# A change to a kernel

A Trainium2 kernel in Tile for eight cores. Each change is traced through the code before it is run; then its result is given, and at the end why.

## The inputs

From the reference program:

~~~python
kernel_name = 'mk_adaln_d2_jaxref_r8_6ee58f'
~~~

The reference program's inputs, by name, type and shape, before any split over the cores:

~~~text
L0_attn_x_bld: bfloat16 [32, 256, 128]
L0_attn_Wq: bfloat16 [128, 16, 64]
L0_attn_Wkv_down: bfloat16 [128, 32]
L0_attn_Wk_up: bfloat16 [32, 16, 64]
L0_attn_Wv_up: bfloat16 [32, 16, 64]
L0_attn_Wout: bfloat16 [16, 64, 128]
L0_ffn_sg_w: bfloat16 [256, 128]
L0_ffn_su_w: bfloat16 [256, 128]
L0_ffn_sd_w: bfloat16 [128, 256]
L0_ffn_router_w: bfloat16 [8, 128]
L0_ffn_routing_bias: bfloat16 [8]
L0_ffn_wg: bfloat16 [8, 256, 128]
L0_ffn_wu: bfloat16 [8, 256, 128]
L0_ffn_wd: bfloat16 [8, 128, 256]
L0_c: bfloat16 [32, 128]
L0_wmod: bfloat16 [128, 768]
L1_attn_W_z: bfloat16 [128, 128]
L1_attn_W_params: bfloat16 [96, 128]
L1_attn_conv_w: bfloat16 [128, 1, 4]
L1_attn_W_dt: bfloat16 [128, 64]
L1_attn_b_dt: bfloat16 [128]
L1_attn_A_log: bfloat16 [128, 16]
L1_attn_D: bfloat16 [128]
L1_attn_W_out: bfloat16 [128, 128]
L1_ffn_W_r: bfloat16 [128, 128]
L1_ffn_W_k: bfloat16 [128, 128]
L1_ffn_W_v: bfloat16 [128, 128]
L1_ffn_mu_r: bfloat16 [128]
L1_ffn_mu_k: bfloat16 [128]
L1_c: bfloat16 [32, 128]
L1_wmod: bfloat16 [128, 768]
~~~

## The kernel

This version passes the check below. Parts that the changes do not touch are left out, as marked.

~~~python
import numpy as np
import concourse.bass as bass
import concourse.tile as tile
from concourse import mybir
F32, F16, BF16 = mybir.dt.float32, mybir.dt.float16, mybir.dt.bfloat16
AF = mybir.ActivationFunctionType
ALU = mybir.AluOpType
AX = mybir.AxisListType
NB = 4
T = 256
NT = NB * T
ALL = [list(range(8))]
def input_shard_spec():
    b = ("core_a", "core_b", "hbm")
    return {
        "L0_attn_x_bld": (b, None, None),
        "L0_c": (b, None),
        "L1_c": (b, None),
    }
def kernel(tc, ins, outs):
    nc = tc.nc
    ins = {k: v[:] for k, v in ins.items()}
    out = outs[0][:]
    V, S, G, PE, SP = nc.vector, nc.scalar, nc.gpsimd, nc.tensor, nc.sync
    with tc.tile_pool(name="const", bufs=1) as cp, \
         tc.tile_pool(name="work", bufs=2) as wp, \
         tc.tile_pool(name="ps1", bufs=2, space=bass.MemoryType.PSUM) as p1, \
         tc.tile_pool(name="ps2", bufs=2, space=bass.MemoryType.PSUM) as p2, \
         tc.tile_pool(name="psa", bufs=2, space=bass.MemoryType.PSUM) as pa, \
         tc.tile_pool(name="dram", bufs=1, space=bass.MemoryType.DRAM) as dp:
        def ps1(dt=F32):
            return p1.tile([128, 512 if dt == F32 else 1024], dt, name="ps1", tag="ps1")
        def ps2(dt=F32):
            return p2.tile([128, 2, 512 if dt == F32 else 1024], dt, name="ps2", tag="ps2")
        def psa(dt=F32):
            return pa.tile([128, 512], dt, name="psa", tag="psa")
        def ct(shape, dt, name):
            return cp.tile(shape, dt, name=name)
        cT = ct([128, 8], BF16, "cT")
        xb = ct([128, 8, 128], BF16, "xb")
        xsrc = ins["L0_attn_x_bld"].rearrange("b (p t) d -> p b (t d)", t=2)
        xv = xb[:].rearrange("p (b t) d -> p b (t d)", t=2)
        with nc.allow_non_contiguous_dma(reason="tiny"):
            S.dma_start(out=cT[:, 0:4], in_=ins["L0_c"].rearrange("b d -> d b"))
            S.dma_start(out=cT[:, 4:8], in_=ins["L1_c"].rearrange("b d -> d b"))
        S.dma_start(out=xv[:, 0:2], in_=xsrc[:, 0:2])
# ... lines 47 to 49 left out
        G.dma_start(out=wmod[0][:], in_=ins["L0_wmod"])
        G.dma_start(out=wmod[1][:], in_=ins["L1_wmod"])
        wout = ct([128, 8, 128], BF16, "wout")
        G.dma_start(out=wout[:], in_=ins["L0_attn_Wout"].rearrange("(g two) k o -> (two k) g o", two=2))
        def tr(name, src, shape):
            t = ct(shape, BF16, name)
            SP.dma_start_transpose(out=t[:], in_=src)
            return t
# ... lines 58 to 62 left out
        rwT = ct([128, 8], BF16, "rwT")
        rbias = ct([128, 8], BF16, "rbias")
        cw = ct([128, 4], BF16, "cw")
        wdt = ct([128, 64], BF16, "wdt")
        vecs = ct([128, 4], BF16, "vecs")
# ... lines 68 to 88 left out
        wvvT = tr("wvvT", ins["L1_ffn_W_v"], [128, 128])
        idf = ct([128, 128], F32, "idf")
        V.memset(idf[:], 0.0)
        G.affine_select(out=idf[:], in_=idf[:], compare_op=ALU.not_equal, fill=1.0, base=0,
                        pattern=[[-1, 128]], channel_multiplier=1)
        idh = ct([128, 128], F16, "idh")
        V.memset(idh[:], 0.0)
        G.affine_select(out=idh[:], in_=idh[:], compare_op=ALU.not_equal, fill=1.0, base=0,
                        pattern=[[-1, 128]], channel_multiplier=1)
        ones32 = ct([128, 32], BF16, "ones32")
        V.memset(ones32[:], 1.0)
        mhalf = ct([128, 4], F32, "mhalf")
        V.memset(mhalf[:], -0.5)
        cf = ct([128, 8], F32, "cf")
        V.tensor_copy(out=cf[:], in_=cT[:])
        th = ct([128, 8], F32, "th")
        S.activation(out=th[:], in_=cf[:], func=AF.Exp, scale=-1.0)
        sc = ct([128, 8], F32, "sc")
        V.tensor_scalar_add(out=th[:], in0=th[:], scalar1=1.0)
        V.reciprocal(out=th[:], in_=th[:])
        V.tensor_tensor(out=sc[:], in0=cf[:], in1=th[:], op=ALU.mult)
        sc3 = ct([128, 2, 3, 4], BF16, "sc3")
# ... lines 111 to 122 left out
        V.reduce_sum(out=mod[:].rearrange("p l j b -> p (l j) b"), in_=pm[:, 0:144].rearrange("p (lj k b) -> p lj b k", k=3, b=4), axis=AX.X)
        modv = mod[:].rearrange("p l (h j) b -> p j (l h) b", j=3)
        V.tensor_scalar_add(out=modv[:, 1], in0=modv[:, 1], scalar1=1.0)
        sg = ct([128, 4, 4], F32, "sg")
        V.tensor_scalar(out=sg[:], in0=modv[:, 2], scalar1=0.0, scalar2=2.0, op0=ALU.is_ge, op1=ALU.mult)
        V.tensor_scalar_add(out=sg[:], in0=sg[:], scalar1=-1.0)
        V.tensor_tensor(out=modv[:, 2], in0=modv[:, 2], in1=sg[:], op=ALU.mult)
        V.tensor_scalar_max(out=modv[:, 2], in0=modv[:, 2], scalar1=0.25)
        V.tensor_tensor(out=modv[:, 2], in0=modv[:, 2], in1=sg[:], op=ALU.mult)
        gate = ct([128, 4, 4, 128], F32, "gate")
        gm = ct([128, 4, 4], F32, "gm")
        gscr = dp.tile([4, 4, 128], F32, name="gscr")
        V.tensor_copy(out=gm[:], in_=modv[:, 2])
        V.tensor_scalar_mul(out=gm[:, 3], in0=gm[:, 3], scalar1=0.5)
# ... lines 137 to 140 left out
        wqk = ct([128, 4, 128], F16, "wqk")
        pq = ps2()
# ... lines 143 to 147 left out
        S.mul(out=wqk[:].rearrange("p (a g) m -> p a (g m)", a=2), in_=pq[:, :, 0:256], mul=0.125)
        wkv4 = ct([128, 4, 32], BF16, "wkv4")
        V.tensor_copy(out=wkv4[:], in_=wkvd[:].unsqueeze(1).broadcast_to([128, 4, 32]))
        w2 = ct([128, 4, 128], F16, "w2")
        def make_w2():
            pw = ps2()
            for s_ in range(16):
                g, r = s_ // 4, s_ % 4
                o, j = 64 * (g // 2), (g % 2) * 4 + r
                PE.matmul(pw[32 * r:32 * r + 32, g // 2, (g % 2) * 128:(g % 2) * 128 + 128], lhsT=wvT[o:o + 64, j, :], rhs=wout[o:o + 64, j, :],
                          start=True, stop=True)
            S.copy(out=w2[:].rearrange("p (a g) m -> p a (g m)", a=2), in_=pw[:, :, 0:256])
# ... lines 160 to 162 left out
        def ln(gr, src, dt=F16, act=False, ps=ps1):
            mv = wp.tile([128, 4, 2], F32, name="mv", tag="mv")
            for t in range(4):
                st = wp.tile([128, 6], F32, name="st", tag="st", bufs=4)
                V.bn_stats(out=st[:], in_=src[:, 4 * gr + t, :])
                V.bn_aggr(out=mv[:, t, :], in_=st[:])
            rs = wp.tile([128, 4], F32, name="rs", tag="rs")
            if act:
                S.activation(out=rs[:], in_=mv[:, :, 1], func=AF.Ln, bias=epst[:, 0:1])
                S.activation(out=rs[:], in_=rs[:], func=AF.Exp, scale=-0.5)
            else:
                G.tensor_scalar(out=rs[:], in0=mv[:, :, 1], scalar1=1e-5, scalar2=None, op0=ALU.add)
                G.tensor_tensor(out=rs[:], in0=rs[:], in1=mhalf[:], op=ALU.pow)
            xn = wp.tile([128, 4, 128], dt, name="xn", tag="xn" + str(dt), bufs=1 if dt == F32 else 2)
            for t in range(4):
                V.tensor_scalar(out=xn[:, t, :], in0=src[:, 4 * gr + t, :], scalar1=mv[:, t, 0:1],
                                scalar2=rs[:, t:t + 1], op0=ALU.subtract, op1=ALU.mult)
            def trans():
                pt = ps(dt)
                for t in range(4):
                    PE.transpose(out=pt[:, t * 128:(t + 1) * 128], in_=xn[:, t, :],
                                 identity=(idf if dt == F32 else idh)[:])
                return pt[:, 0:512]
            return trans
        def nat(ap):
            return ap.rearrange("d (p t) -> d t p", t=2)
        def tp(ap):
            return ap.rearrange("d (t p) -> d t p", t=2)
        def resid(gr, gi, ps, src):
            tmp = wp.tile([128, 2, 2, 128], F32, name="tmp", tag="tmp", bufs=1)
            xs = x[:, 4 * gr:4 * gr + 4, :].rearrange("p (b t) d -> p b t d", t=2)
            V.tensor_tensor(out=tmp[:], in0=ps.rearrange("p (b t d) -> p b t d", b=2, t=2),
                            in1=gate[:, gi, 2 * gr:2 * gr + 2].unsqueeze(2).broadcast_to([128, 2, 2, 128]), op=ALU.mult)
            V.tensor_tensor(out=x[:, 4 * gr:4 * gr + 4, :], in0=src[:, 4 * gr:4 * gr + 4, :],
                            in1=tmp[:].rearrange("p b t d -> p (b t) d"), op=ALU.add)
        h1 = ct([128, NT], F16, "h1")
        qz = ct([128, 2, 8, 2, 256], BF16, "qz")
        qzv = qz[:].rearrange("p g r b d -> p (g r b d)").bitcast(F16).rearrange("p (k g c) -> p k g c", k=2, g=4)
        qT, zT = qzv[:, 0], qzv[:, 1]
        latT = ct([128, NT], F16, "latT")
        lat = ct([128, 8, 32], F16, "lat")
        def qk(gr):
            tr_ = ln(gr, xb, act=True)
            yield
            yield
            pt = tr_()
            yield
            for b in (2 * gr, 2 * gr + 1):
                c0 = b * T
                if gr:
                    V.tensor_scalar(out=nat(h1[:, c0:c0 + T]), in0=tp(pt[:, (b % 2) * T:(b % 2) * T + T]), scalar1=mod[:, 0, 1, b:b + 1],
                                    scalar2=mod[:, 0, 0, b:b + 1], op0=ALU.mult, op1=ALU.add)
                else:
                    S.activation(out=nat(h1[:, c0:c0 + T]), in_=tp(pt[:, (b % 2) * T:(b % 2) * T + T]), func=AF.Identity,
                                 scale=mod[:, 0, 1, b:b + 1], bias=mod[:, 0, 0, b:b + 1])
            yield
            c0 = gr * 512
            pl = ps1()
            PE.matmul(pl[:], lhsT=wkv4[:].rearrange("p a c -> p (a c)"), rhs=h1[:, c0:c0 + 512], start=True, stop=True)
            V.tensor_copy(out=latT[:, c0:c0 + 512], in_=pl[:])
            yield
            pl = ps1()
            for t in range(4):
                PE.matmul(pl[:, 32 * t:32 * t + 32], lhsT=h1[:, c0 + 128 * t:c0 + 128 * t + 128], rhs=wkvd[:],
                          start=True, stop=True)
            V.tensor_copy(out=lat[:, 4 * gr:4 * gr + 4, :].rearrange("p a c -> p (a c)"), in_=pl[:, 0:128])
            for g in range(4):
                yield
                pq = ps1()
                PE.matmul(pq[:], lhsT=wqk[:, g, :], rhs=h1[:, c0:c0 + 512], start=True, stop=True)
                V.tensor_copy(out=qT[:, g, c0:c0 + 512], in_=pq[:])
        po_of = {}
        marks = {}
        def attn_out(b):
            c0 = b * T
            gr = b // 2
            if b % 2 == 0:
                po_of[gr] = ps1()
            po = po_of[gr]
            for t in range(2):
                yield
                o = (b % 2) * 256 + t * 128
                for g in range(4):
                    PE.matmul(po[:, o:o + 128], lhsT=zT[:, g, c0 + t * 128:c0 + t * 128 + 128], rhs=w2[:, g, :],
                              start=(g == 0), stop=(g == 3))
            if b % 2:
                resid(gr, 0, po[:], xb)
        live = {}
        def attn_s(h):
            i, hh = h // 2, h % 2
            b, g = i // 4, i % 4
            c0 = b * T
            ps = ps2()
            for k in range(2):
                for j in range(2):
                    r = 32 * (hh * 2 + j)
                    if k == 0:
                        PE.matmul(ps[:, j, 0:256], lhsT=latT[r:r + 32, c0:c0 + 128], rhs=qT[r:r + 32, g, c0:c0 + T], start=True, stop=True)
                    else:
                        PE.matmul(ps[:, j, 256:384], lhsT=latT[r:r + 32, c0 + 128:c0 + 256], rhs=qT[r:r + 32, g, c0 + 128:c0 + T], start=True, stop=True)
            return ps
        def attn_e(h, ps):
            pp = wp.tile([128, 2, 512], BF16, name="pp", tag="pp", bufs=6)
            S.activation(out=pp[:, :, 0:384], in_=ps[:, :, 0:384], func=AF.Exp)
            dg = pp[:].rearrange("p j (k q) -> p j k q", q=256)[:, :, :, 0:128]
            marks["sel"] = G.affine_select(out=dg, in_=dg, compare_op=ALU.is_ge, fill=0.0, base=0,
                                           pattern=[[0, 2], [0, 2], [1, 128]], channel_multiplier=-1)
            live.setdefault(h // 2, []).append(pp)
        def attn_pv(i, k):
            b, g = i // 4, i % 4
            c0 = b * T
            if k == 0:
                live[i].append(psa())
            zd = live[i][2]
            for t in range(2):
                lh = lat[:, 2 * b + t, :] if k else ones32[:]
                for n in range(4):
                    r = 32 * n
                    src = live[i][n // 2][:, n % 2, 0:256] if t == 0 else live[i][n // 2][:, n % 2, 256:384]
                    PE.matmul(zd[r:r + 32, k * 256 + t * 128:k * 256 + 256], lhsT=lh, rhs=src, start=(t == 0), stop=(t == 1))
            if k == 0:
                rd = wp.tile([128, 256], F32, name="rd", tag="rd")
                live[i].append(rd)
                if i % 2:
                    V.reciprocal(out=rd[:], in_=zd[:, 0:256])
                else:
                    S.activation(out=rd[:], in_=zd[:, 0:256], func=AF.Ln)
                    S.activation(out=rd[:], in_=rd[:], func=AF.Exp, scale=-1.0)
            else:
                rd = live.pop(i)[3]
                marks["z"] = V.tensor_tensor(out=tp(zT[:, g, c0:c0 + T]), in0=nat(zd[:, 256:512]), in1=nat(rd[:]), op=ALU.mult)
        h2 = ct([128, NT], F16, "h2")
        wscr = dp.tile([2, 8, 512], F16, name="wscr")
        cscr = dp.tile([2, 16, 512], F16, name="cscr")
        cB = ct([128, 2, 16, 512], F16, "cB")
        rw32 = ct([128, 8], F32, "rw32")
        rb32 = ct([128, 8], F32, "rb32")
        NE = 9
        def router(gr):
            c0 = gr * 512
            tr_ = ln(gr, x, F32, act=(gr == 0))
            yield
            yield
            pt = tr_()
            yield
            h32 = wp.tile([128, 512], F32, name="h32", tag="h32", bufs=1)
            for b in (2 * gr, 2 * gr + 1):
                o = (b % 2) * T
                V.tensor_scalar(out=h32[:, o:o + T], in0=pt[:, o:o + T], scalar1=mod[:, 0, 4, b:b + 1], scalar2=mod[:, 0, 3, b:b + 1],
                                op0=ALU.mult, op1=ALU.add)
            G.tensor_copy(out=h2[:, c0:c0 + 512], in_=h32[:])
            yield
            pl = ps1()
            for t in range(4):
                PE.matmul(pl[:, t * 8:t * 8 + 8], lhsT=h32[:, t * 128:(t + 1) * 128], rhs=rw32[:], start=True, stop=True)
            yield
            lg = wp.tile([128, 4, 8], F32, name="lg", tag="lg")
            V.tensor_tensor(out=lg[:], in0=pl[:, 0:32].rearrange("p (t e) -> p t e", t=4),
                            in1=rb32[:].unsqueeze(1).broadcast_to([128, 4, 8]), op=ALU.add)
            pr = wp.tile([128, 4, 8], F32, name="pr", tag="pr")
            S.activation(out=pr[:], in_=lg[:], func=AF.Exp, scale=-1.0)
            m1 = wp.tile([128, 4], F32, name="m1", tag="m1")
            V.reduce_max(out=m1[:], in_=lg[:], axis=AX.X)
            l2 = wp.tile([128, 4, 8], F32, name="l2", tag="l2")
            fl = lambda a: a[:].rearrange("p a b -> p (a b)")
            bc = m1[:].unsqueeze(2).broadcast_to([128, 4, 8])
            V.tensor_tensor(out=l2[:], in0=lg[:], in1=bc, op=ALU.is_ge)
            V.scalar_tensor_tensor(out=fl(l2), in0=fl(l2), scalar=-1e30, in1=fl(lg), op0=ALU.mult, op1=ALU.add)
            V.reduce_max(out=m1[:], in_=l2[:], axis=AX.X)
            V.tensor_tensor(out=l2[:], in0=lg[:], in1=bc, op=ALU.is_ge)
            V.tensor_scalar_add(out=pr[:], in0=pr[:], scalar1=1.0)
            V.reciprocal(out=pr[:], in_=pr[:])
            V.tensor_tensor(out=pr[:], in0=pr[:], in1=l2[:], op=ALU.mult)
            V.reduce_sum(out=m1[:], in_=pr[:], axis=AX.X)
            V.reciprocal(out=m1[:], in_=m1[:])
            wt = wp.tile([128, 8, 4], F16, name="wt", tag="wt")
            V.tensor_tensor(out=wt[:].rearrange("p e t -> p t e"), in0=pr[:], in1=bc, op=ALU.mult)
            yield
            yield
            yield
            pw_ = ps1(F16)
            PE.transpose(out=pw_[0:32, 0:128], in_=wt[:].rearrange("p e t -> p (e t)"), identity=idh[:])
            wr = wp.tile([32, 128], F16, name="wr", tag="wr")
            V.tensor_copy(out=wr[:], in_=pw_[0:32, 0:128])
            SP.dma_start(out=wscr[gr].rearrange("e (t p) -> (e t) p", t=4), in_=wr[:])
            for q in range(4):
                SP.dma_start(out=cB[:, gr, 2 * q:2 * q + 2, :], in_=wscr[gr, 2 * q:2 * q + 2, :].partition_broadcast(128))
        def experts(gr):
            acc = psa()
            c0 = gr * 512
            hx = h2[:, c0:c0 + 512]
            W, sls, hes = {}, {}, {}
            def gate_up(e):
                if e == 0:
                    W[e] = sgT[:], suT[:], sdT[:], hx
                else:
                    o = (e - 1) * 256
                    xet = wp.tile([128, 512], F16, name="xe", tag="xe", bufs=3)
                    G.tensor_tensor(out=xet[:], in0=cB[:, gr, e - 1, :], in1=hx, op=ALU.mult)
                    W[e] = wgT[:, o:o + 256], wuT[:, o:o + 256], wdT[:, :, (e - 1) * 128:e * 128], xet[:]
                pg = ps2()
                sls[e] = wp.tile([128, 2, 512], F16, name="sl", tag="sl")
                for j in range(2):
                    PE.matmul(pg[:, j, :], lhsT=W[e][0][:, j * 128:(j + 1) * 128], rhs=hx, start=True, stop=True)
                marks["silu"] = S.activation(out=sls[e][:], in_=pg[:], func=AF.Silu)
            def up(e):
                hes[e] = wp.tile([128, 2, 512], F16, name="he", tag="he", bufs=3)
                for j in range(2):
                    pu = ps1()
                    marks["pe"] = PE.matmul(pu[:], lhsT=W[e][1][:, j * 128:(j + 1) * 128], rhs=W[e][3], start=True, stop=True)
                    marks["dve"] = V.tensor_tensor(out=hes[e][:, j, :], in0=pu[:], in1=sls[e][:, j, :], op=ALU.mult)
            def down(e):
                for t in range(4):
                    for j in range(2):
                        PE.matmul(acc[:, t * 128:(t + 1) * 128], lhsT=hes[e][:, j, t * 128:(t + 1) * 128], rhs=W[e][2][:, j, :],
                                  start=(e == 0 and t == 0 and j == 0), stop=(e == NE - 1 and j == 1), skip_group_check=True)
            gate_up(0)
            for e in range(NE):
                if e + 1 < NE:
                    gate_up(e + 1)
                up(e)
                if e:
                    down(e - 1)
                yield
            down(NE - 1)
            resid(gr, 1, acc[:], x)
        h3 = ct([128, NB, T + 3], F16, "h3")
        dcw = ct([128, 4, 128], F16, "dcw")
        wdtT = ct([64, 128], BF16, "wdtT")
        vf = ct([128, 4], F32, "vf")
        A = ct([128, 16], F32, "A")
        dgA = ct([128, 16, 128], BF16, "dgA")
        dgM = ct([128, 16, 128], BF16, "dgM")
        wrA = ct([128, 2, 128], F16, "wrA")
        wkA = ct([128, 2, 128], F16, "wkA")
        h4 = ct([128, NB, T + 1], F16, "h4")
        def ssm_consts():
            V.memset(h3[:, :, 0:3], 0.0)
            V.memset(h4[:, :, 0:1], 0.0)
            V.tensor_copy(out=rw32[:], in_=rwT[:])
            V.tensor_copy(out=rb32[:], in_=rbias[:])
            V.tensor_copy(out=vf[:], in_=vecs[:])
            idb = ct([128, 128], BF16, "idb")
            V.tensor_copy(out=idb[:], in_=idh[:])
            yield
            pt = ps1(BF16)
            PE.transpose(out=pt[0:64, 0:128], in_=wdt[:], identity=idb[:])
            V.tensor_copy(out=wdtT[:], in_=pt[0:64, 0:128])
            S.activation(out=A[:], in_=alog[:], func=AF.Exp)
            V.tensor_scalar_mul(out=A[:], in0=A[:], scalar1=-1.0)
            mk = ct([128, 16], F32, "mk")
            V.tensor_scalar(out=mk[:], in0=A[:], scalar1=-1e-5, scalar2=None, op0=ALU.is_gt)
            rA = ct([128, 16], F32, "rA")
            V.tensor_scalar_add(out=rA[:], in0=A[:], scalar1=1e-10)
            V.scalar_tensor_tensor(out=rA[:], in0=mk[:], scalar=-1.0, in1=rA[:], op0=ALU.mult, op1=ALU.add)
            V.reciprocal(out=rA[:], in_=rA[:])
            nm = ct([128, 16], F32, "nm")
            V.tensor_scalar(out=nm[:], in0=mk[:], scalar1=-1.0, scalar2=1.0, op0=ALU.mult, op1=ALU.add)
            V.tensor_tensor(out=rA[:], in0=rA[:], in1=nm[:], op=ALU.mult)
            omu = ct([128, 2], F32, "omu")
            V.tensor_scalar(out=omu[:], in0=vf[:, 2:4], scalar1=-1.0, scalar2=1.0, op0=ALU.mult, op1=ALU.add)
            yield
            bi = lambda n: idb[:].unsqueeze(1).broadcast_to([128, n, 128])
            bs = lambda v, n: v.unsqueeze(2).broadcast_to([128, n, 128])
            G.tensor_tensor(out=dcw[:], in0=bi(4), in1=bs(cw[:], 4), op=ALU.mult)
            yield
            for q in range(4):
                o = slice(4 * q, 4 * q + 4)
                G.tensor_tensor(out=dgA[:, o], in0=bi(4), in1=bs(rA[:, o], 4), op=ALU.mult)
                yield
                G.tensor_tensor(out=dgM[:, o], in0=bi(4), in1=bs(mk[:, o], 4), op=ALU.mult)
                yield
            for i, (wa, w) in enumerate(((wrA, wrT), (wkA, wkkT))):
                G.tensor_scalar(out=wa[:, 0, :], in0=w[:], scalar1=vf[:, 2 + i:3 + i], scalar2=0.0, op0=ALU.mult, op1=ALU.add)
                G.tensor_scalar(out=wa[:, 1, :], in0=w[:], scalar1=omu[:, i:i + 1], scalar2=0.0, op0=ALU.mult, op1=ALU.add)
                yield
        sz = ct([128, NT], F16, "sz")
        u = ct([128, NT], F16, "u")
        uS = ct([128, NB, T], F16, "uS")
        dtS = ct([128, NB, T], F32, "dtS")
        dtu = ct([128, NB, T], BF16, "dtu")
        ut = ct([64, NT], F16, "ut")
        cTs = ct([16, NT], F16, "cTs")
        def fl2(ap):
            return ap.rearrange("p b t -> p (b t)")
        def ssm_pre(gr, ps):
            c0 = gr * 512
            B = slice(2 * gr, 2 * gr + 2)
            tr_ = ln(gr, x, ps=ps)
            yield
            yield
            pt = tr_()
            yield
            for b in (2 * gr, 2 * gr + 1):
                o = (b % 2) * T
                S.activation(out=nat(h3[:, b, 3:]), in_=tp(pt[:, o:o + T]), func=AF.Identity, scale=mod[:, 1, 1, b:b + 1], bias=mod[:, 1, 0, b:b + 1])
            yield
            pc = ps()
            for k in range(4):
                PE.matmul(pc[:], lhsT=dcw[:, k, :], rhs=h3[:, B, k:k + T], start=(k == 0), stop=(k == 3))
            S.activation(out=u[:, c0:c0 + 512], in_=pc[:], func=AF.Silu)
            pp_ = ps()
            PE.matmul(pp_[0:64, :], lhsT=wpT[:, 0:64], rhs=h3[:, B, 3:], start=True, stop=True)
            V.tensor_copy(out=ut[:, c0:c0 + 512], in_=pp_[0:64, :])
            yield
            pz = ps()
            PE.matmul(pz[:], lhsT=wzT[:], rhs=h3[:, B, 3:], start=True, stop=True)
            S.activation(out=sz[:, c0:c0 + 512], in_=pz[:], func=AF.Silu)
            pd = ps()
            PE.matmul(pd[:], lhsT=wdtT[:], rhs=ut[:, c0:c0 + 512], start=True, stop=True)
            pdr = pd[:].rearrange("p (b t) -> p b t", b=2)
            S.activation(out=dtS[:, B, 1:], in_=pdr[:, :, 0:T - 1], func=AF.Softplus, bias=vf[:, 0:1])
            S.activation(out=dtS[:, B, 0:1], in_=pdr[:, :, 0:1], func=AF.Softplus, bias=vf[:, 0:1])
            u2 = u[:, c0:c0 + 512].rearrange("p (b t) -> p b t", b=2)
            V.tensor_copy(out=uS[:, B, 1:], in_=u2[:, :, 0:T - 1])
            V.tensor_copy(out=uS[:, B, 0:1], in_=u2[:, :, 0:1])
            G.tensor_tensor(out=dtu[:, B], in0=dtS[:, B], in1=uS[:, B], op=ALU.mult)
            yield
            pcT = ps()
            PE.matmul(pcT[0:16, :], lhsT=wpT[:, 80:96], rhs=h3[:, B, 3:], start=True, stop=True)
            V.tensor_copy(out=cTs[:, c0:c0 + 512], in_=pcT[0:16, :])
            SP.dma_start(out=cscr[gr], in_=cTs[:, c0:c0 + 512])
            for q in range(4):
                SP.dma_start(out=cB[:, gr, q * 4:q * 4 + 4, :], in_=cscr[gr, q * 4:q * 4 + 4, :].partition_broadcast(128))
            yield
        yg = ct([128, NT], F16, "yg")
        def ssm(gr):
            c0 = gr * 512
            B = slice(2 * gr, 2 * gr + 2)
# ... lines 492 to 494 left out
            def front(n):
                a = wp.tile([128, 2, T], F32, name="a", tag="a", bufs=4)
                S.activation(out=a[:], in_=dtS[:, B], func=AF.Exp, scale=A[:, n:n + 1])
                ee = wp.tile([128, 2, T], F16, name="ee", tag="ee", bufs=3)
                marks["act"] = S.activation(out=ee[:], in_=a[:], func=AF.Copy, bias=-1.0)
                fa = wp.tile([128, 2, T], F16, name="fa", tag="fa", bufs=3)
# ... lines 501 to 507 left out
            def back(n):
                a, pf = live2.pop(n)
                hs = wp.tile([128, 2, T], F16, name="hs", tag="hs", bufs=3)
# ... lines 511 to 513 left out
                hc = wp.tile([128, 2, T], F16, name="hc", tag="hc", bufs=3)
# ... lines 515 to 523 left out
            ysb = wp.tile([128, 512], F32, name="ysb", tag="ysb", bufs=1)
# ... lines 525 to 530 left out
        def tail(gr):
            c0 = gr * 512
            B = slice(2 * gr, 2 * gr + 2)
            po = ps1()
            for t in range(4):
                PE.matmul(po[:, t * 128:(t + 1) * 128], lhsT=yg[:, c0 + t * 128:c0 + t * 128 + 128], rhs=woT[:], start=True, stop=True)
            resid(gr, 2, po[:], x)
            yield
            tr_ = ln(gr, x)
            yield
            yield
            pt = tr_()
            yield
            for b in (2 * gr, 2 * gr + 1):
                o = (b % 2) * T
                S.activation(out=nat(h4[:, b, 1:]), in_=tp(pt[:, o:o + T]), func=AF.Identity, scale=mod[:, 1, 4, b:b + 1], bias=mod[:, 1, 3, b:b + 1])
            yield
            pk, pr_ = ps1(), ps1()
            for i in range(2):
                PE.matmul(pk[:], lhsT=wkA[:, i, :], rhs=h4[:, B, 1 - i:T + 1 - i], start=(i == 0), stop=(i == 1))
# ... lines 551 to 555 left out
            ka = wp.tile([128, 512], F16, name="ka", tag="ka", bufs=1)
            S.activation(out=ka[:], in_=pk[:], func=AF.Relu)
            k2 = wp.tile([128, 512], F16, name="k2", tag="k2", bufs=1)
# ... lines 559 to 561 left out
            tr_ = wp.tile([128, 512], F32, name="tr_", tag="tr_", bufs=1)
            S.activation(out=tr_[:], in_=pr_[:], func=AF.Tanh, scale=0.5)
            rg = wp.tile([128, 2, 2, 128], F32, name="rg", tag="rg", bufs=1)
# ... lines 565 to 577 left out
        def send(gr):
# ... lines 579 to 582 left out
            for b in range(2):
                SP.dma_start(out=out.rearrange("(r b) (p t) d -> b p r (t d)", b=NB, t=2)[2 * gr + b], in_=every[:, gr, :, b, :])
        def weave(main, filler=None, at=()):
            for i, _ in enumerate(main):
                if filler is not None and i in at:
                    next(filler, None)
            if filler is not None:
                for _ in filler:
                    pass
        def drain(g):
            for _ in g:
                pass
        ET = mybir.EngineType
        drain(qk(0))
        make_w2()
        fill = {h: [] for h in range(36)}
        def place(gen, hs):
            for h in hs:
                fill[h].append(gen)
        place(qk(1), range(1, 13))
        place(attn_out(0), range(10, 13))
        place(ssm_consts(), [12, 13, 14, 15, 16, 17, 18, 19, 20, 21, 22, 23, 24, 25])
        place(attn_out(1), range(18, 21))
        place(router(0), range(22, 34))
        place(attn_out(2), range(26, 29))
        with tc.manual_schedule(engines={ET.PE, ET.Activation}):
            pss = {0: attn_s(0), 1: attn_s(1)}
            for h in range(34):
                if h < 32:
                    attn_e(h, pss.pop(h))
                if h + 2 < 32:
                    pss[h + 2] = attn_s(h + 2)
                if h >= 2:
                    attn_pv(h // 2 - 1, h % 2)
                for gen in fill[h]:
                    next(gen, None)
            drain(attn_out(3))
        for gs in fill.values():
            for gen in gs:
                drain(gen)
        with tc.issue_after(marks["sel"].ins):
            for gr in range(2):
                G.memset(every[:, gr, 0, 0, 0:1], 0.0)
        ex0 = experts(0)
        rt1 = router(1)
        for i in range(12):
            next(rt1, None)
            if i in (3, 5, 7, 9, 11):
                next(ex0, None)
        drain(rt1)
        weave(ex0)
        weave(experts(1), ssm_pre(0, psa), at=(0, 1, 2, 3, 4, 5, 6))
        weave(ssm(0), ssm_pre(1, ps1), at=(0, 1, 2, 3, 4, 5, 6))
        weave(ssm(1), tail(0), at=(2, 3, 4, 5, 6, 8, 10))
        for _ in tail(1):
            pass
~~~

## The check

Each version is built for the chip and then run in the instruction-level simulator with its race detector on. The run must end, and the outputs must be finite and agree with the reference within bounds. A version can fail by a data race, a semaphore race, a deadlock, NaN or inf, wrong values, a read of memory that it has not written, or a refusal by the build. The simulator fills memory that was never written with NaN and refuses most reads of bytes that still belong to an earlier tile. Tile gives a tile its slot at its first write; tiles of one tag take their slots in the order in which the code first writes them, while other ready work may be reordered; a deadlock over slots is found when the kernel is built. The race detector takes semaphore waits and drains, with what follows from them, as order. Queue order serves between TensorE's matmuls and transposes, except in the row-tile case below; on another engine it does not order a compute instruction's write after an earlier compute instruction's read, whatever the distance. It also counts as data races, when nothing orders them, two engines on one PSUM bank and 32-partition quadrant, reads included; two matmuls from different row tiles of one tiling mode into one bank and quadrant; and two Pool instructions in which different Q7 cores both read or both write the same 16 partitions, the cores being counted from each operand's start partition. A wait on an engine's compute instruction covers its earlier compute instructions. Most reads of SBUF or PSUM bytes last written under another tensor's name are refused, padding included.

## Change 1, to the kernel above

~~~diff
--- before.py
+++ after.py
@@ -1,4 +1,4 @@
-import numpy as np
+import math
 import concourse.bass as bass
 import concourse.tile as tile
 from concourse import mybir
@@ -10,6 +10,7 @@
 T = 256
 NT = NB * T
 ALL = [list(range(8))]
+LIMIT = 75.0
 def input_shard_spec():
     b = ("core_a", "core_b", "hbm")
     return {
@@ -28,8 +29,13 @@
          tc.tile_pool(name="ps2", bufs=2, space=bass.MemoryType.PSUM) as p2, \
          tc.tile_pool(name="psa", bufs=2, space=bass.MemoryType.PSUM) as pa, \
          tc.tile_pool(name="dram", bufs=1, space=bass.MemoryType.DRAM) as dp:
+        p1state = {"n": 0, "only": None}
         def ps1(dt=F32):
-            return p1.tile([128, 512 if dt == F32 else 1024], dt, name="ps1", tag="ps1")
+            p1state["n"] += 1
+            tag = p1state["only"] or "AB" + str(p1state["n"] % 2)
+            return p1.tile([128, 512 if dt == F32 else 1024], dt, name="ps1", tag=tag, bufs=1)
+        def psden():
+            return p1.tile([128, 512], F32, name="psden", tag="AB1", bufs=1)
         def ps2(dt=F32):
             return p2.tile([128, 2, 512 if dt == F32 else 1024], dt, name="ps2", tag="ps2")
         def psa(dt=F32):
@@ -95,8 +101,25 @@
         V.memset(idh[:], 0.0)
         G.affine_select(out=idh[:], in_=idh[:], compare_op=ALU.not_equal, fill=1.0, base=0,
                         pattern=[[-1, 128]], channel_multiplier=1)
-        ones32 = ct([128, 32], BF16, "ones32")
-        V.memset(ones32[:], 1.0)
+        oh = ct([128, 4, 32], BF16, "oh")
+        V.memset(oh[:], 0.0)
+        V.memset(oh[:, 0, 8:32], 1.0)
+        for g in range(4):
+            V.memset(oh[:, g, g:g + 5:4], 1.0)
+        sel = ct([128, 4, 4, 32], BF16, "sel")
+        G.memset(sel[:], 0.0)
+        for o in (0, -4):
+            G.affine_select(out=sel[:], in_=sel[:], compare_op=ALU.not_equal, fill=1.0, base=o,
+                            pattern=[[-1, 4], [-32, 4], [0, 32]], channel_multiplier=1)
+        nlo = ct([128, 1], F32, "nlo")
+        nlo16 = ct([128, 4, 4], F32, "nlo16")
+        G.memset(nlo16[:], 0.0)
+        G.affine_select(out=nlo16[:], in_=nlo16[:], compare_op=ALU.not_equal, fill=1.0, base=0,
+                        pattern=[[-1, 4], [-32, 4]], channel_multiplier=1)
+        V.reduce_sum(out=nlo[:], in_=nlo16[:].rearrange("p a b -> p (a b)"), axis=AX.X)
+        V.tensor_scalar_add(out=nlo[:], in0=nlo[:], scalar1=-1.0)
+        ebase = ct([128, 8], F32, "ebase")
+        V.memset(ebase[:], math.e)
         mhalf = ct([128, 4], F32, "mhalf")
         V.memset(mhalf[:], -0.5)
         cf = ct([128, 8], F32, "cf")
@@ -204,7 +227,6 @@
         def qk(gr):
             tr_ = ln(gr, xb, act=True)
             yield
-            yield
             pt = tr_()
             yield
             for b in (2 * gr, 2 * gr + 1):
@@ -221,33 +243,39 @@
             PE.matmul(pl[:], lhsT=wkv4[:].rearrange("p a c -> p (a c)"), rhs=h1[:, c0:c0 + 512], start=True, stop=True)
             V.tensor_copy(out=latT[:, c0:c0 + 512], in_=pl[:])
             yield
+            pq = ps1()
+            PE.matmul(pq[:], lhsT=wqk[:, 0, :], rhs=h1[:, c0:c0 + 512], start=True, stop=True)
+            V.tensor_copy(out=qT[:, 0, c0:c0 + 512], in_=pq[:])
+            yield
             pl = ps1()
             for t in range(4):
                 PE.matmul(pl[:, 32 * t:32 * t + 32], lhsT=h1[:, c0 + 128 * t:c0 + 128 * t + 128], rhs=wkvd[:],
                           start=True, stop=True)
             V.tensor_copy(out=lat[:, 4 * gr:4 * gr + 4, :].rearrange("p a c -> p (a c)"), in_=pl[:, 0:128])
-            for g in range(4):
-                yield
+            yield
+            for g in range(1, 4):
                 pq = ps1()
                 PE.matmul(pq[:], lhsT=wqk[:, g, :], rhs=h1[:, c0:c0 + 512], start=True, stop=True)
                 V.tensor_copy(out=qT[:, g, c0:c0 + 512], in_=pq[:])
-        po_of = {}
+                yield
+            bound(gr)
+            yield
         marks = {}
         def attn_out(b):
             c0 = b * T
-            gr = b // 2
-            if b % 2 == 0:
-                po_of[gr] = ps1()
-            po = po_of[gr]
+            po = ps1()
             for t in range(2):
-                yield
-                o = (b % 2) * 256 + t * 128
                 for g in range(4):
-                    PE.matmul(po[:, o:o + 128], lhsT=zT[:, g, c0 + t * 128:c0 + t * 128 + 128], rhs=w2[:, g, :],
+                    PE.matmul(po[:, t * 128:t * 128 + 128], lhsT=zT[:, g, c0 + t * 128:c0 + t * 128 + 128], rhs=w2[:, g, :],
                               start=(g == 0), stop=(g == 3))
-            if b % 2:
-                resid(gr, 0, po[:], xb)
-        live = {}
+                if t == 0:
+                    yield
+            tmp = wp.tile([128, 2, 128], F32, name="tmpa", tag="tmp", bufs=1)
+            V.tensor_tensor(out=tmp[:], in0=po[:, 0:256].rearrange("p (t d) -> p t d", t=2),
+                            in1=gate[:, 0, b:b + 1].broadcast_to([128, 2, 128]), op=ALU.mult)
+            V.tensor_tensor(out=x[:, 2 * b:2 * b + 2, :], in0=xb[:, 2 * b:2 * b + 2, :], in1=tmp[:], op=ALU.add)
+            yield
+        live, zds, zus, dens = {}, {}, {}, {}
         def attn_s(h):
             i, hh = h // 2, h % 2
             b, g = i // 4, i % 4
@@ -270,33 +298,120 @@
             live.setdefault(h // 2, []).append(pp)
         def attn_pv(i, k):
             b, g = i // 4, i % 4
+            if k == 0:
+                if g == 0:
+                    dens[b] = psden()
+                ps, o = dens[b], 0
+            else:
+                if g % 2 == 0:
+                    zds[b] = psa()
+                ps, o = zds[b], (g % 2) * 256
+            for t in range(2):
+                for r in range(4):
+                    lh = lat[:, 2 * b + t, :] if k else oh[:, g, :]
+                    src = live[i][r // 2][:, r % 2, 0:256] if t == 0 else live[i][r // 2][:, r % 2, 256:384]
+                    if k:
+                        PE.matmul(ps[32 * r:32 * r + 32, o + t * 128:o + 256], lhsT=lh, rhs=src, start=(t == 0), stop=(t == 1))
+                    else:
+                        PE.matmul(ps[32 * r:32 * r + 32, t * 128:256], lhsT=lh, rhs=src, start=(g == 0 and t == 0), stop=(g == 3 and t == 1),
+                                  skip_group_check=True)
+            if k and g % 2:
+                zu = wp.tile([128, 2, 256], F32, name="zu", tag="zu", bufs=3)
+                V.tensor_copy(out=zu[:].rearrange("p a q -> p (a q)"), in_=ps[:])
+                zus[b, g // 2] = zu
+            if k:
+                live.pop(i)
+        def norm(b):
             c0 = b * T
-            if k == 0:
-                live[i].append(psa())
-            zd = live[i][2]
+            rd = wp.tile([128, 256], F32, name="rd", tag="rd", bufs=1)
+            S.activation(out=rd[:], in_=dens[b][:, 0:256], func=AF.Ln)
+            marks["rd"] = S.activation(out=rd[:], in_=rd[:], func=AF.Exp, scale=-1.0)
+            rh = wp.tile([128, 2, 256], BF16, name="rh", tag="rh", bufs=1)
+            V.tensor_copy(out=rh[:, 0], in_=rd[:])
+            V.scalar_tensor_tensor(out=rh[:, 1], in0=rh[:, 0], scalar=nlo[:, 0:1], in1=rd[:], op0=ALU.mult, op1=ALU.add)
+            yield
+            yield
+            yield
+            for a in range(2):
+                pr = ps1()
+                for g in range(2):
+                    PE.matmul(pr[:, g * 256:g * 256 + 256], lhsT=sel[:, 2 * a + g].rearrange("p r d -> p (r d)"), rhs=rh[:, 1], start=True, stop=True)
+                v = lambda ap: ap.rearrange("p g (q t) -> p g t q", t=2)
+                marks["z"] = V.tensor_tensor(out=zT[:, 2 * a:2 * a + 2, c0:c0 + T].rearrange("p g (t q) -> p g t q", t=2),
+                                             in0=v(zus[b, a][:]), in1=v(pr[:].rearrange("p (g q) -> p g q", g=2)), op=ALU.mult)
+                yield
+        blk = ct([128, 4], F32, "blk")
+        V.memset(blk[:], 1.0)
+        G.affine_select(out=blk[:], in_=blk[:], compare_op=ALU.is_ge, fill=0.0, base=0, pattern=[[-32, 4]], channel_multiplier=1)
+        G.affine_select(out=blk[:], in_=blk[:], compare_op=ALU.is_ge, fill=0.0, base=31, pattern=[[32, 4]], channel_multiplier=-1)
+        aq = ct([128, 2, 4, 2], F32, "aq")
+        l2m = ct([128, 8], F32, "l2m")
+        flag = ct([1, 1], mybir.dt.int32, "flag")
+        def bound(gr):
+            c0 = gr * 512
+            V.tensor_reduce(out=aq[:, gr], in_=qT[:, :, c0:c0 + 512].rearrange("p g (b t) -> p g b t", b=2), op=ALU.max, axis=AX.X,
+                            apply_absolute_value=True)
+            sq = wp.tile([128, 4, 32], F32, name="sq", tag="sq", bufs=1)
+            lt = lat[:, 4 * gr:4 * gr + 4, :]
+            V.tensor_tensor(out=sq[:], in0=lt, in1=lt, op=ALU.mult)
+            V.reduce_sum(out=l2m[:, 4 * gr:4 * gr + 4], in_=sq[:], axis=AX.X)
+        def bound_flag():
+            aqf = aq[:].rearrange("p a g b -> p (a g b)")
+            V.tensor_tensor(out=aqf, in0=aqf, in1=aqf, op=ALU.mult)
+            lm = ct([128, 1], F32, "lm")
+            V.reduce_max(out=lm[:], in_=l2m[:], axis=AX.X)
+            pb = ps1()
+            PE.matmul(pb[0:4, 0:16], lhsT=blk[:], rhs=aqf, start=True, stop=True)
+            qm = ct([4, 1], F32, "qm")
+            V.reduce_max(out=qm[:], in_=pb[0:4, 0:16], axis=AX.X)
+            pb = ps1()
+            PE.matmul(pb[0:1, 0:128], lhsT=lm[:], rhs=idf[:], start=True, stop=True)
+            PE.matmul(pb[0:1, 128:132], lhsT=qm[:], rhs=idf[0:4, 0:4], start=True, stop=True)
+            b2 = ct([1, 2], F32, "b2")
+            V.reduce_max(out=b2[:, 0:1], in_=pb[0:1, 0:128], axis=AX.X)
+            V.reduce_max(out=b2[:, 1:2], in_=pb[0:1, 128:132], axis=AX.X)
+            V.tensor_tensor(out=b2[:, 0:1], in0=b2[:, 0:1], in1=b2[:, 1:2], op=ALU.mult)
+            V.tensor_scalar(out=flag[:], in0=b2[:, 0:1], scalar1=LIMIT * LIMIT, scalar2=None, op0=ALU.is_le)
+        def slow_attn(b, g):
+            c0 = b * T
+            z = psa()
             for t in range(2):
-                lh = lat[:, 2 * b + t, :] if k else ones32[:]
-                for n in range(4):
-                    r = 32 * n
-                    src = live[i][n // 2][:, n % 2, 0:256] if t == 0 else live[i][n // 2][:, n % 2, 256:384]
-                    PE.matmul(zd[r:r + 32, k * 256 + t * 128:k * 256 + 256], lhsT=lh, rhs=src, start=(t == 0), stop=(t == 1))
-            if k == 0:
-                rd = wp.tile([128, 256], F32, name="rd", tag="rd")
-                live[i].append(rd)
-                if i % 2:
-                    V.reciprocal(out=rd[:], in_=zd[:, 0:256])
-                else:
-                    S.activation(out=rd[:], in_=zd[:, 0:256], func=AF.Ln)
-                    S.activation(out=rd[:], in_=rd[:], func=AF.Exp, scale=-1.0)
-            else:
-                rd = live.pop(i)[3]
-                marks["z"] = V.tensor_tensor(out=tp(zT[:, g, c0:c0 + T]), in0=nat(zd[:, 256:512]), in1=nat(rd[:]), op=ALU.mult)
+                n = 128 * (t + 1)
+                sb = wp.tile([128, 4, 256], F32, name="sb", tag="sb", bufs=1)
+                for a in range(2):
+                    ps = ps2()
+                    for j in range(2):
+                        r = 32 * (2 * a + j)
+                        PE.matmul(ps[:, j, 0:n], lhsT=qT[r:r + 32, g, c0 + 128 * t:c0 + 128 * t + 128], rhs=latT[r:r + 32, c0:c0 + n], start=True, stop=True)
+                    V.tensor_copy(out=sb[:, 2 * a:2 * a + 2, 0:n], in_=ps[:, :, 0:n])
+                dg = sb[:, :, 128 * t:128 * t + 128]
+                G.affine_select(out=dg, in_=dg, compare_op=ALU.is_ge, fill=-3e38, base=0, pattern=[[0, 4], [-1, 128]], channel_multiplier=1)
+                mx = wp.tile([128, 4], F32, name="mx", tag="mx", bufs=1)
+                V.reduce_max(out=mx[:], in_=sb[:, :, 0:n], axis=AX.X)
+                V.tensor_tensor(out=sb[:, :, 0:n], in0=sb[:, :, 0:n], in1=mx[:].unsqueeze(2).broadcast_to([128, 4, n]), op=ALU.subtract)
+                S.activation(out=sb[:, :, 0:n], in_=sb[:, :, 0:n], func=AF.Exp)
+                V.reduce_sum(out=mx[:], in_=sb[:, :, 0:n], axis=AX.X)
+                V.reciprocal(out=mx[:], in_=mx[:])
+                p16 = wp.tile([128, 4, 256], F16, name="p16", tag="sl")
+                V.tensor_tensor(out=p16[:, :, 0:n], in0=sb[:, :, 0:n], in1=mx[:].unsqueeze(2).broadcast_to([128, 4, n]), op=ALU.mult)
+                for k in range(t + 1):
+                    pt = ps1(F16)
+                    for r in range(4):
+                        PE.transpose(out=pt[:, r * 128:r * 128 + 128], in_=p16[:, r, k * 128:k * 128 + 128], identity=idh[:])
+                    pT = wp.tile([128, 512], F16, name="pT", tag="xe", bufs=3)
+                    V.tensor_copy(out=pT[:], in_=pt[:, 0:512])
+                    for r in range(4):
+                        PE.matmul(z[32 * r:32 * r + 32, 128 * t:128 * t + 128], lhsT=lat[:, 2 * b + k, :], rhs=pT[:, r * 128:r * 128 + 128],
+                                  start=(k == 0), stop=(k == t))
+            V.tensor_copy(out=tp(zT[:, g, c0:c0 + T]), in_=nat(z[:, 0:256]))
         h2 = ct([128, NT], F16, "h2")
         wscr = dp.tile([2, 8, 512], F16, name="wscr")
         cscr = dp.tile([2, 16, 512], F16, name="cscr")
         cB = ct([128, 2, 16, 512], F16, "cB")
         rw32 = ct([128, 8], F32, "rw32")
         rb32 = ct([128, 8], F32, "rb32")
+        V.tensor_copy(out=rw32[:], in_=rwT[:])
+        V.tensor_copy(out=rb32[:], in_=rbias[:])
         NE = 9
         def router(gr):
             c0 = gr * 512
@@ -310,7 +425,7 @@
                 o = (b % 2) * T
                 V.tensor_scalar(out=h32[:, o:o + T], in0=pt[:, o:o + T], scalar1=mod[:, 0, 4, b:b + 1], scalar2=mod[:, 0, 3, b:b + 1],
                                 op0=ALU.mult, op1=ALU.add)
-            G.tensor_copy(out=h2[:, c0:c0 + 512], in_=h32[:])
+            V.tensor_copy(out=h2[:, c0:c0 + 512], in_=h32[:])
             yield
             pl = ps1()
             for t in range(4):
@@ -319,24 +434,33 @@
             lg = wp.tile([128, 4, 8], F32, name="lg", tag="lg")
             V.tensor_tensor(out=lg[:], in0=pl[:, 0:32].rearrange("p (t e) -> p t e", t=4),
                             in1=rb32[:].unsqueeze(1).broadcast_to([128, 4, 8]), op=ALU.add)
-            pr = wp.tile([128, 4, 8], F32, name="pr", tag="pr")
-            S.activation(out=pr[:], in_=lg[:], func=AF.Exp, scale=-1.0)
-            m1 = wp.tile([128, 4], F32, name="m1", tag="m1")
-            V.reduce_max(out=m1[:], in_=lg[:], axis=AX.X)
+            m12 = wp.tile([128, 2, 4], F32, name="m12", tag="m12")
+            V.reduce_max(out=m12[:, 0], in_=lg[:], axis=AX.X)
+            ge1 = wp.tile([128, 4, 8], F32, name="ge1", tag="ge1")
             l2 = wp.tile([128, 4, 8], F32, name="l2", tag="l2")
             fl = lambda a: a[:].rearrange("p a b -> p (a b)")
-            bc = m1[:].unsqueeze(2).broadcast_to([128, 4, 8])
-            V.tensor_tensor(out=l2[:], in0=lg[:], in1=bc, op=ALU.is_ge)
-            V.scalar_tensor_tensor(out=fl(l2), in0=fl(l2), scalar=-1e30, in1=fl(lg), op0=ALU.mult, op1=ALU.add)
-            V.reduce_max(out=m1[:], in_=l2[:], axis=AX.X)
-            V.tensor_tensor(out=l2[:], in0=lg[:], in1=bc, op=ALU.is_ge)
-            V.tensor_scalar_add(out=pr[:], in0=pr[:], scalar1=1.0)
-            V.reciprocal(out=pr[:], in_=pr[:])
-            V.tensor_tensor(out=pr[:], in0=pr[:], in1=l2[:], op=ALU.mult)
-            V.reduce_sum(out=m1[:], in_=pr[:], axis=AX.X)
-            V.reciprocal(out=m1[:], in_=m1[:])
+            bc = lambda v: v.unsqueeze(2).broadcast_to([128, 4, 8])
+            V.tensor_tensor(out=ge1[:], in0=lg[:], in1=bc(m12[:, 0]), op=ALU.is_ge)
+            V.scalar_tensor_tensor(out=fl(l2), in0=fl(ge1), scalar=-1e30, in1=fl(lg), op0=ALU.mult, op1=ALU.add)
+            V.reduce_max(out=m12[:, 1], in_=l2[:], axis=AX.X)
+            V.tensor_tensor(out=l2[:], in0=l2[:], in1=bc(m12[:, 1]), op=ALU.is_ge)
+            m12f = m12[:].rearrange("p a b -> p (a b)")
+            V.tensor_scalar_mul(out=m12f, in0=m12f, scalar1=-1.0)
+            if gr == 0:
+                S.activation(out=m12f, in_=m12f, func=AF.Exp)
+            else:
+                G.tensor_tensor(out=m12f, in0=ebase[:], in1=m12f, op=ALU.pow)
+            V.tensor_scalar_add(out=m12f, in0=m12f, scalar1=1.0)
+            V.reciprocal(out=m12f, in_=m12f)
+            sm = wp.tile([128, 4], F32, name="sm", tag="sm")
+            V.tensor_tensor(out=sm[:], in0=m12[:, 0], in1=m12[:, 1], op=ALU.add)
+            V.reciprocal(out=sm[:], in_=sm[:])
+            V.tensor_tensor(out=m12[:], in0=m12[:], in1=sm[:].unsqueeze(1).broadcast_to([128, 2, 4]), op=ALU.mult)
+            V.tensor_tensor(out=ge1[:], in0=ge1[:], in1=bc(m12[:, 0]), op=ALU.mult)
+            V.tensor_tensor(out=l2[:], in0=l2[:], in1=bc(m12[:, 1]), op=ALU.mult)
             wt = wp.tile([128, 8, 4], F16, name="wt", tag="wt")
-            V.tensor_tensor(out=wt[:].rearrange("p e t -> p t e"), in0=pr[:], in1=bc, op=ALU.mult)
+            V.tensor_tensor(out=wt[:].rearrange("p e t -> p t e"), in0=ge1[:], in1=l2[:], op=ALU.add)
+            yield
             yield
             yield
             yield
@@ -347,6 +471,7 @@
             SP.dma_start(out=wscr[gr].rearrange("e (t p) -> (e t) p", t=4), in_=wr[:])
             for q in range(4):
                 SP.dma_start(out=cB[:, gr, 2 * q:2 * q + 2, :], in_=wscr[gr, 2 * q:2 * q + 2, :].partition_broadcast(128))
+            yield
         def experts(gr):
             acc = psa()
             c0 = gr * 512
@@ -399,15 +524,14 @@
         def ssm_consts():
             V.memset(h3[:, :, 0:3], 0.0)
             V.memset(h4[:, :, 0:1], 0.0)
-            V.tensor_copy(out=rw32[:], in_=rwT[:])
-            V.tensor_copy(out=rb32[:], in_=rbias[:])
-            V.tensor_copy(out=vf[:], in_=vecs[:])
             idb = ct([128, 128], BF16, "idb")
             V.tensor_copy(out=idb[:], in_=idh[:])
             yield
             pt = ps1(BF16)
             PE.transpose(out=pt[0:64, 0:128], in_=wdt[:], identity=idb[:])
             V.tensor_copy(out=wdtT[:], in_=pt[0:64, 0:128])
+            yield
+            V.tensor_copy(out=vf[:], in_=vecs[:])
             S.activation(out=A[:], in_=alog[:], func=AF.Exp)
             V.tensor_scalar_mul(out=A[:], in0=A[:], scalar1=-1.0)
             mk = ct([128, 16], F32, "mk")
@@ -421,7 +545,6 @@
             V.tensor_tensor(out=rA[:], in0=rA[:], in1=nm[:], op=ALU.mult)
             omu = ct([128, 2], F32, "omu")
             V.tensor_scalar(out=omu[:], in0=vf[:, 2:4], scalar1=-1.0, scalar2=1.0, op0=ALU.mult, op1=ALU.add)
-            yield
             bi = lambda n: idb[:].unsqueeze(1).broadcast_to([128, n, 128])
             bs = lambda v, n: v.unsqueeze(2).broadcast_to([128, n, 128])
             G.tensor_tensor(out=dcw[:], in0=bi(4), in1=bs(cw[:], 4), op=ALU.mult)
@@ -429,13 +552,11 @@
             for q in range(4):
                 o = slice(4 * q, 4 * q + 4)
                 G.tensor_tensor(out=dgA[:, o], in0=bi(4), in1=bs(rA[:, o], 4), op=ALU.mult)
-                yield
                 G.tensor_tensor(out=dgM[:, o], in0=bi(4), in1=bs(mk[:, o], 4), op=ALU.mult)
                 yield
             for i, (wa, w) in enumerate(((wrA, wrT), (wkA, wkkT))):
                 G.tensor_scalar(out=wa[:, 0, :], in0=w[:], scalar1=vf[:, 2 + i:3 + i], scalar2=0.0, op0=ALU.mult, op1=ALU.add)
                 G.tensor_scalar(out=wa[:, 1, :], in0=w[:], scalar1=omu[:, i:i + 1], scalar2=0.0, op0=ALU.mult, op1=ALU.add)
-                yield
         sz = ct([128, NT], F16, "sz")
         u = ct([128, NT], F16, "u")
         uS = ct([128, NB, T], F16, "uS")
@@ -450,9 +571,7 @@
             B = slice(2 * gr, 2 * gr + 2)
             tr_ = ln(gr, x, ps=ps)
             yield
-            yield
             pt = tr_()
-            yield
             for b in (2 * gr, 2 * gr + 1):
                 o = (b % 2) * T
                 S.activation(out=nat(h3[:, b, 3:]), in_=tp(pt[:, o:o + T]), func=AF.Identity, scale=mod[:, 1, 1, b:b + 1], bias=mod[:, 1, 0, b:b + 1])
@@ -538,9 +657,7 @@
             yield
             tr_ = ln(gr, x)
             yield
-            yield
             pt = tr_()
-            yield
             for b in (2 * gr, 2 * gr + 1):
                 o = (b % 2) * T
                 S.activation(out=nat(h4[:, b, 1:]), in_=tp(pt[:, o:o + T]), func=AF.Identity, scale=mod[:, 1, 4, b:b + 1], bias=mod[:, 1, 3, b:b + 1])
@@ -593,46 +710,63 @@
             for _ in g:
                 pass
         ET = mybir.EngineType
+        p1state["only"] = "AB0"
         drain(qk(0))
         make_w2()
-        fill = {h: [] for h in range(36)}
+        fill = {h: [] for h in range(40)}
         def place(gen, hs):
             for h in hs:
                 fill[h].append(gen)
-        place(qk(1), range(1, 13))
-        place(attn_out(0), range(10, 13))
-        place(ssm_consts(), [12, 13, 14, 15, 16, 17, 18, 19, 20, 21, 22, 23, 24, 25])
-        place(attn_out(1), range(18, 21))
-        place(router(0), range(22, 34))
-        place(attn_out(2), range(26, 29))
-        with tc.manual_schedule(engines={ET.PE, ET.Activation}):
+        def bflag():
+            bound_flag()
+            yield
+        norms = [norm(b) for b in range(NB)]
+        outs_ = [attn_out(b) for b in range(NB)]
+        rt0 = router(0)
+        place(qk(1), range(1, 12))
+        for b in range(3):
+            place(norms[b], range(8 * b + 10, 8 * b + 15))
+            place(outs_[b], range(8 * b + 15, 8 * b + 18))
+        place(bflag(), [19])
+        place(rt0, range(26, 34))
+        with tc.manual_schedule(engines={ET.PE}):
             pss = {0: attn_s(0), 1: attn_s(1)}
             for h in range(34):
                 if h < 32:
                     attn_e(h, pss.pop(h))
-                if h + 2 < 32:
-                    pss[h + 2] = attn_s(h + 2)
                 if h >= 2:
                     attn_pv(h // 2 - 1, h % 2)
                 for gen in fill[h]:
                     next(gen, None)
-            drain(attn_out(3))
-        for gs in fill.values():
-            for gen in gs:
-                drain(gen)
+                if h + 2 < 32:
+                    pss[h + 2] = attn_s(h + 2)
+            next(norms[3])
+            drain(rt0)
+            drain(norms[3])
+        fr = nc.values_load(flag[0:1, 0:1], min_val=0, max_val=1)
+        with tc.If(fr == 0):
+            for b in range(NB):
+                for g in range(4):
+                    slow_attn(b, g)
+            for b in range(3):
+                drain(attn_out(b))
+            drain(router(0))
+        p1state["only"] = None
+        drain(outs_[3])
         with tc.issue_after(marks["sel"].ins):
             for gr in range(2):
                 G.memset(every[:, gr, 0, 0, 0:1], 0.0)
+        sc_ = ssm_consts()
+        rt1 = router(1)
         ex0 = experts(0)
-        rt1 = router(1)
         for i in range(12):
             next(rt1, None)
-            if i in (3, 5, 7, 9, 11):
+            if i % 2:
                 next(ex0, None)
         drain(rt1)
-        weave(ex0)
-        weave(experts(1), ssm_pre(0, psa), at=(0, 1, 2, 3, 4, 5, 6))
-        weave(ssm(0), ssm_pre(1, ps1), at=(0, 1, 2, 3, 4, 5, 6))
-        weave(ssm(1), tail(0), at=(2, 3, 4, 5, 6, 8, 10))
+        weave(ex0, sc_, at=(0, 1, 2, 3, 4, 5, 6, 7, 8))
+        weave(experts(1), ssm_pre(0, psa), at=(1, 2, 3, 4, 5))
+        weave(ssm(0), ssm_pre(1, ps1), at=(1, 2, 3, 4, 5))
+        weave(ssm(1), tail(0), at=(2, 4, 6, 8, 10))
         for _ in tail(1):
             pass
~~~

### Trace

1. Hunks in order.
- Imports: `numpy` becomes `math`; `LIMIT` is added.
- `ps1`: tag `AB0`/`AB1`, one buffer each, or only the tag in `p1state["only"]`; `psden` is tied to `AB1`.
- Constants: `ones32` becomes `oh`, `sel`, `nlo`, `ebase`.
- `qk`: yields moved, `bound(gr)` added. `attn_out`: one PSUM tile per b.
- `attn_pv`: denominators of four g share one `psden` bank; numerators go through `zu`. `norm`, `bound_flag`, `slow_attn` are new.
- `router`: sigmoid of two maxima, `V` copy to `h2`. `rw32`/`rb32` copies move earlier.
- `ssm_consts`: yields moved and removed; `ssm_pre`, `tail`: yields removed.
- Schedule: only PE is manual; a `tc.If` fallback is added; weaves move.

2. PSUM space: `AB0` and `AB1` are 1 bank each, `ps2` 2×2, `psa` 2: 8 banks, as the memory has. SBUF grows by `zu` 6144 B, `sb` 4096 B, `sel` and `rh` 1024 B each and small tiles, less 1024 B of `rd`. `p16` is 4·256·2 = 2048 B, equal to `sl`; `pT` is 1024 B, equal to `xe`. The total cannot be formed, because several allocations are left out.

3. Are the denominators right? `oh[:, g]` has ones in columns g and g+4; g=0 also has 8 to 31. So partition 32r+g and 32r+g+4 gather head g of quadrant r, and rows 8–31 hold a positive g=0 sum, so Ln never sees 0. `start=(g == 0 and t == 0)` is issued once per quadrant r and covers columns 0:256. The Trainium skill's PSUM page says such a start clears the bank over the written quadrants only; the t=1 matmul then adds at 128:256, and g=1..3 add without start. No other tile takes AB1 meanwhile. Correct.

4. Numerators: g even uses columns 0:256 of `zds[b]`, g odd 256:512. The odd start clears bits, not data, and the even group is finished. `V.tensor_copy` reads the whole bank after both. Correct.

5. Can `dens[1]` overwrite `dens[0]` or deadlock? At h=10, `attn_pv(4, 0)` writes the new AB1 tile, while `norm(0)`, which reads `dens[0]`, follows in `fill[10]`. PE order is fixed, so that matmul waits for release of `dens[0]`. The release depends on the Ln, which needs only the matmuls up to h=8. Activation is no longer in `manual_schedule(engines={ET.PE})`, so Ln may go ahead of any blocked work. For b=1, Ln needs `rd` (one buffer), freed by `V` reads of `rd` for b=0, which need `rh`, free at first. For norm(1), `rh` waits for PE matmuls at h=13 and 14, earlier than h=18. No cycle.

6. Could AB0 deadlock during the manual part, with one buffer? The danger is a tile held over a yield while PE must write another. `qk(1)` holds `pt` from h=2 to h=3 with nobody else there; it ends by h=11. `norm(0)` uses `pr` at h=13 and 14, `attn_out(0)` holds `po` over h=15 and 16. `bflag` is at h=19, norm(1) at 21–22, out(1) at 23–24. Router(0): h=28 writes `pt`, h=30 `pl`; its wait steps are h=31–33, with `pw_` only in `drain(rt0)`. norm(2) uses h=29, 30; out(2) holds `po` over h=31 and 32, where rt0 issues no matmul. At h=29 `pr` waits for `V` reads of `pt`, traced later but on an engine that is not manual. At h=31 `po` waits for the read of `pl` likewise. It closes.

7. `zu` has three buffers: at h=13 `zus[0,0]`, `zus[0,1]` and `zus[1,0]` are live; `zus[1,1]` comes at h=17, after norm(0) ended at h=14. `ps2`: attn_s(h+2) follows attn_e(h), so two slots serve.

8. `norm` values: `nlo` is 0 at rows 32r+0..3 and −1 elsewhere, so `rh[:, 1]` holds the bf16 reciprocal in the low rows and its remainder in rows +4..7. `sel` is one at p=32r+g and 32r+g+4 for all 32 output columns, so `pr` is the sum of both parts. The z layout, `(q t)` in and `(t q)` out, equals the old `nat`/`tp`. One PSUM input per Vector instruction. Correct.

9. Bound: `aq` is filled by bound(0) and bound(1) (h=10), `l2m` likewise, `bflag` runs at h=19. `blk` marks p in 32r..32r+31. Norm products below 75 keep exp finite in bf16 and fp32. Two matmuls of K=128 and K=4 share a bank at quadrant 0; both start at row 0, so they are not two row tiles of one mode. The second start keeps the data.

10. Fallback: scores at j=0,1 go to separate banks of `ps2`, so row tiles do not meet. `p16` and `sb` are read only at columns 0:n they wrote. z writes column tiles per r, with t=1 starting after t=0 is complete. The block redoes attn_out(0..2) and router(0) from `xb`, so nothing accumulates twice; `drain(outs_[3])` follows on either branch. `rt0` and `norms[3]` are finished before the block, so no `work` or PSUM tile of theirs straddles it.

11. Router: `l2` is the second maximum, the two sigmoids are normalised, `wt` is their sum. `pow` on GpSimd with base e gives exp(−m) for gr=1; `ebase` is [128,8], matching. `rw32`/`rb32` are written before router(0).

12. Later weaves: ex0 takes 6 steps beside rt1; `pt` and `pl` of rt1 are read before the next ex0 step. `sc_` is drained in `weave(ex0, sc_)` before `ssm_pre` reads `vf`, `dcw`, `wdtT`. `experts(1)` holds one `psa` slot and `ssm_pre(0, psa)` cycles the other. `pk, pr_` take different tags by parity. Parts of ssm and tail are left out, so their other PSUM uses rest unseen.

13. Weighing: no printed line yields a fault. The riskiest access is the AB1 rewrite at h=10 ahead of its Ln in code order, closed by `manual_schedule(engines={ET.PE})` leaving Activation free. Remaining risk is the `tc.If` block, the SBUF total and unseen lines. A pass is forecast.

Verdict before the run: it passes the check (chance of passing: 77 in 100).

### Result

The version passed the check.

## Why change 1 passed

A near version read memory that it had not written, or went out of bounds:

~~~text
concourse.bass_interp.WorkerFailure: Worker process crashed during simulation: 1 (exit code 1), 2 (exit code 1), 3 (exit code 1), 4 (exit code 1), 5 (exit code 1), 6 (exit code 1), 7 (exit code 1), 8 (exit code 1)
Worker 1 raised RuntimeError: Attempt to read data for sbuf tensor cB_293 (id: 63) accessed memory that's uninitialized
(The other workers' errors are in this exception's `raised`, and on stderr.)
~~~

From that version to this one:

~~~diff
--- before.py
+++ after.py
@@ -741,4 +741,6 @@
                 if h + 2 < 32:
                     pss[h + 2] = attn_s(h + 2)
+            next(norms[3])
+            drain(rt0)
             drain(norms[3])
         fr = nc.values_load(flag[0:1, 0:1], min_val=0, max_val=1)
~~~

The change deletes the loop `for gs in fill.values()` whose `drain(gen)` finished every placed generator. `place(rt0, range(26, 34))` advances the router only 8 times. By the printed code, 9 yields precede `pw_ = ps1(F16)`, so the eighth call stops at the third of the four yields after `wt`. The transpose, the `wscr` store and the four loads into `cB[:, gr, 2 * q:2 * q + 2, :]` come only with the tenth call. `drain(rt0)` supplies it.

The near version lacks `next(norms[3])` and `drain(rt0)`, and its run stopped with "cB_293 ... accessed memory that's uninitialized". The reader is likely `in0=cB[:, gr, e - 1, :]` in `experts(0)`; the message names no instruction. The other earlier writer, `router(0)` under `tc.If(fr == 0)`, likely did not run, as it would have filled those bytes. `drain(norms[3])` stands in both versions, so the missing `next` only changes where norm 3's first part is placed.

In the kernel before the change, 8 yields preceded `pw_`, so the 12 calls from `range(22, 34)` already protected the same read, and the final loop found nothing left of this router. The rule, that a Python generator emits nothing past its last `next` and never-written bytes are refused at a read like this one, comes from the code and the message.

On a chip. No chip run of this version is shown, and a pass in the simulator leaves that open.

The trace in hindsight. Step 6 decided it, placing the tail in the drain ("`pw_` only in `drain(rt0)`"); step 10 used it ("`rt0` and `norms[3]` are finished before the block"). Step 6 placed the calls by h, but neither step stated the 8 calls against 9 yields, nor set them beside the deleted `fill` loop, and step 13 named the AB1 rewrite as riskiest instead.

Step 11 is false in "`l2` is the second maximum": that value is `m12[:, 1]`, while `l2` becomes the `is_ge` mask, later scaled by the second weight.

Step 2's open SBUF total is settled by the build. Steps 12 and 13 lean on left-out lines of `ssm` and `tail`; the pass settles those for the simulator. The fallback arm of step 10 was likely not run, so its values stay unproved.

To carry over. When a change deletes a loop that drains placed generators, count each generator's yields against its scheduled `next` calls and find the line that runs the rest before its output is read.
